# A change to a kernel

A Trainium2 kernel in raw Bass. Each change is traced through the code before it is run; then its result is given, and at the end why.

## The inputs

From the reference program:

~~~python
kernel_name = 'mk_gnn_resnorm_d1_gnn_r8_82d4e1'
~~~

The reference program's inputs, by name, type and shape:

~~~text
x: float32 [12500, 128]
src: int32 [200000]
dst: int32 [200000]
edge_attr_42: float32 [200000, 42]
edge_weight: float32 [200000]
node_vec: float32 [12500]
L0_gnn_w_rel1: float32 [10, 128, 128]
L0_gnn_root1: float32 [128, 128]
L0_gnn_b1: float32 [128]
L0_gnn_w_rel2: float32 [10, 128, 128]
L0_gnn_root2: float32 [128, 128]
L0_gnn_b2: float32 [128]
~~~

## The kernel

This version passes the check below. Parts that the changes do not touch are left out, as marked.

~~~python
import concourse.bass as bass
from concourse import mybir
from contextlib import ExitStack
F32 = mybir.dt.float32
BF16 = mybir.dt.bfloat16
I32 = mybir.dt.int32
U32 = mybir.dt.uint32
ALU = mybir.AluOpType
ACT = mybir.ActivationFunctionType
AX = mybir.AxisListType
N = 12500
E = 200000
C = 128
R = 10
MSG = 42
TYPE0 = 16
P = 128
GT = 8
# ... lines 19 to 29 left out
NBLOCK = -(-N // P)
# ... lines 31 to 45 left out
def general_path(nc, ctx, branch_sems, x, src, dst, edge_attr, w_rel1, root1, b1, w_rel2, root2, b2, out, table1, table2,
# ... lines 47 to 49 left out
    with mem:
        def sb(name, shape, dt=F32):
            return mem.enter_context(nc.sbuf_tensor("g_" + name, shape, dt))
        def sem(name):
            shared = next(free, None)
            return ctx.enter_context(nc.semaphore("g_" + name)) if shared is None else shared
        ident = sb("ident", [P, P])
# ... lines 57 to 90 left out
        x_in = sb("x_in", [P, XR, C])
        h_s = sb("h_s", [P, 2, P])
        y_out = sb("y_out", [P, 2, RC])
        rows = sb("rows", [P, U, GT, C])
        wall = [rows[:, 0:2, :, :].rearrange("p s j c -> p (s j) c")[:, 0:R, :], sb("wall1", [P, R, C])]
        idx_s = sb("idx_s", [P, U, GT], U32)
        hit = sb("hit", [P, U, GT, W], BF16)
        hit_typ = sb("hit_typ", [P, U, GT, R], BF16)
# ... lines 99 to 107 left out
        S = room[:, 0:2 * GT * W].rearrange("p (q j w) -> p q j w", q=2, j=GT)
# ... lines 109 to 114 left out
        ps_agg = mem.enter_context(nc.psum_tensor("g_ps_agg", [P, 512], F32))
        ps_cnt = mem.enter_context(nc.psum_tensor("g_ps_cnt", [P, 512], F32))
        ps_y = [mem.enter_context(nc.psum_tensor(f"g_ps_y{k}", [P, 512], F32)) for k in range(3)]
# ... lines 118 to 129 left out
        attr_used = sem("attr_used")
# ... lines 131 to 139 left out
        x_loaded = [sem(f"x_loaded{r}") for r in range(XR)]
        xt_ready = sem("xt_ready")
        xt_done = sem("xt_done")
        y_ready = sem("y_ready")
        y_taken = sem("y_taken")
# ... lines 145 to 148 left out
        idx_ready = sem("idx_ready")
# ... lines 150 to 154 left out
        hit_ready = sem("hit_ready")
        cnt_ready = sem("cnt_ready")
        cnt_done = sem("cnt_done")
        S_ready = sem("S_ready")
        agg_ready = sem("agg_ready")
        agg_done = sem("agg_done")
        own = sem("own")
        held = sem("held")
# ... lines 163 to 185 left out
        def load_attr(eng, i, last=False, done=None):
# ... lines 187 to 276 left out
            def load_x(b, r):
                n = LASTN if isinstance(b, int) and b == NBLOCK - 1 else P
                sp.dma_start(x_in[0:n, r, :], x[bass.ds(b * P, n), :]).then_inc(x_loaded[r], 16)
# ... lines 280 to 365 left out
            def take_xt(b, q, n, used):
                act.wait_ge(xt_ready, b + 1)
                if used is not None:
                    act.wait_ge(root_ready, used)
                a_.copy(h_s[:, q, 0:n], ps_xt[q][:, 0:n]).then_inc(xt_done, 1)
# ... lines 371 to 407 left out
            def next_indices(l, i, s):
                act.wait_ge(agg_ready, i * U + (l * NGROUP + s + 1))
                if l == 0 and s == 0:
                    act.wait_ge(typed, i + 2)
                give_indices(i * U + (U + s), s)
            def relu(u, last=False):
                n = P + LASTN if last else 2 * P
                a_.activation(h_s[:, :, :].rearrange("p q n -> p (q n)")[:, 0:n], acc[:, bass.ds(u * (2 * P), n)],
                              ACT.Relu).then_inc(relu_done, 1)
# ... lines 417 to 445 left out
            def root_of_variance(u):
                act.wait_ge(fin_z, u + 2)
                a_.activation(std[:, :], mv[:, :, 1], ACT.Sqrt, bias=eps[:, 0:1]).then_inc(fin_std, 1)
# ... lines 449 to 474 left out
            def turn_x(w, r, n=P, first=False):
                w, r = w + r // XR, r % XR
                q = r % 2
                pe.wait_ge(x_loaded[r], w * 16 + 16)
                if not first:
                    pe.wait_ge(xt_done, w * XR + (r - 1))
                t_.transpose(ps_xt[q][:, 0:n], x_in[0:n, r, :], ident[0:n, 0:n]).then_inc(xt_ready, 1)
# ... lines 482 to 513 left out
            def count(slot):
                for j in range(GT):
                    last = t_.matmul(counts, lhsT=hit_typ[:, slot, j, :], rhs=hit[:, slot, j, :],
                                     start=(j == 0), stop=(j == GT - 1))
                return last
# ... lines 519 to 619 left out
        def general_dve(dve):
            v_ = nc.vector
            steps = [0]
            def link(ins):
                steps[0] += 1
                ins.then_inc(own, 1)
                dve.wait_ge(own, steps[0])
# ... lines 627 to 665 left out
            G_ = NGROUP
# ... lines 667 to 691 left out
            def bc1(ap, n, w):
                return ap.rearrange("p (u w) -> p u w", u=1).to_broadcast([P, n, w])
# ... lines 694 to 752 left out
            def add_counts(g):
                win = count_window(row_count, g)
                dve.wait_ge(cnt_ready, g + 1)
                dve.wait_ge(cnt_done, g + 1)
                v_.tensor_tensor(win, counts, win, ALU.add).then_inc(cnt_done, 1)
# ... lines 758 to 763 left out
            def make_S(i, s):
                return v_.tensor_tensor(S[:, s % 2, :, :], hit[:, s, :, :], bc(tiles(c_t, i * U + s), GT, W),
                                        ALU.mult)
            def add_sums(l, i, s):
                g = i * U + s
                base = dve.value_load(row_base[0:1, bass.ds(g, 1)], min_val=0, max_val=N - 1)
                dve.wait_ge(agg_ready, g + (l * NGROUP + 1))
                dve.wait_ge(agg_done, g + (l * NGROUP + 1))
                win = acc[:, bass.ds(base, W)]
                v_.tensor_tensor(win, sums, win, ALU.add).then_inc(agg_done, 1)
# ... lines 774 to 917 left out
PER = 7
LAPS = NBLOCK // PER
OCTS = 2 * NBLOCK
QUADS = 2 * OCTS
TPAD = 8 * OCTS
# ... lines 923 to 930 stand in the diff
HALFT = E - FULLT * P
NATF = (CHUNKS - 1) * P
OFFMAX = QWIN - TWIN
TOPMAX = RN - QWIN - 3 * P
# ... lines 935 to 939 left out
def gnn_kernel(nc, x, src, dst, edge_attr, w_rel1, root1, b1, w_rel2, root2, b2, out, table1, table2,
               type_row, row_scratch):
    ctx = ExitStack()
    with ctx:
        def sb(name, shape, dt=F32):
            return ctx.enter_context(nc.sbuf_tensor(name, shape, dt))
        def ps(name):
            return ctx.enter_context(nc.psum_tensor(name, [P, 512], F32))
        def sem(name):
            return ctx.enter_context(nc.semaphore(name))
# ... lines 950 to 955 left out
        turned = sem("turned")
# ... lines 957 to 963 left out
        held = sem("held")
# ... lines 965 to 967 left out
        attr_used = sem("attr_used")
        typ_step = sem("typ_step")
        typ_ready = sem("typ_ready")
        typ_turned = sem("typ_turned")
        typ_taken = sem("typ_taken")
# ... lines 973 to 981 stand in the diff
        fold_read = sem("fold_read")
        fold_done = sem("fold_done")
        x_loaded = [sem(f"x_loaded{k}") for k in range(PER)]
        xt_ready = sem("xt_ready")
        xt_taken = sem("xt_taken")
        rc_turned = sem("rc_turned")
        rc_step = sem("rc_step")
        rc_done = sem("rc_done")
        y_ready = sem("y_ready")
        y_taken = sem("y_taken")
# ... lines 992 to 998 left out
        fin_std = sem("fin_std")
# ... lines 1000 to 1007 stand in the diff
            nc, ctx, branch_sems, x, src, dst, edge_attr, w_rel1, root1, b1, w_rel2, root2, b2, out, table1, table2,
            type_row, row_scratch)
        ident = sb("ident", [P, P])
        iota_c = sb("iota_c", [P, TCOL])
# ... lines 1012 to 1015 left out
        spread = sb("spread", [P, 16, GT])
# ... lines 1017 to 1024 stand in the diff
        nat_d = sb("nat_d", [P, CHUNKS, P])
        nat_r = sb("nat_r", [P, CHUNKS, P])
        idx_t = sb("idx_t", [P, TPAD], U32)
# ... lines 1028 to 1036 stand in the diff
        flag_i = sb("flag_i", [1, 1], I32)
        sorted_p = sb("sorted_p", [P, 1])
# ... lines 1039 to 1041 left out
        typ_p = sb("typ_p", [P, 2 * GT])
# ... lines 1043 to 1051 stand in the diff
        rc_s = sb("rc_s", [P, R])
        rc_all = sb("rc_all", [P, NBLOCK * R])
        wall = [sb(f"wall{l}", [P, R, C]) for l in range(2)]
        root = [sb(f"root{l}", [P, C]) for l in range(2)]
        x_in = sb("x_in", [P, PER, C])
        xt_s = sb("xt_s", [P, P])
        prod = sb("prod", [P, R + 4, C])
        z_s = sb("z_s", [P, C])
        h_s = sb("h_s", [P, C])
        o_s = sb("o_s", [P, C])
        stats = sb("stats", [P, 6])
        mv = sb("mv", [P, 2])
# ... lines 1064 to 1073 stand in the diff
        def laps(eng, singly=1):
            for start, end in [(0, 1), (1, LAPS - singly), *((n, n + 1) for n in range(LAPS - singly, LAPS))]:
                if end - start == 1:
                    yield start, start == 0, end == LAPS
# ... lines 1078 to 1088 left out
        def bc1(ap, n, w):
            return ap.rearrange("p (u w) -> p u w", u=1).to_broadcast([P, n, w])
# ... lines 1091 to 1137 left out
        def _(sp):
# ... lines 1139 to 1157 left out
            def load_x(l, b, k):
                n = block_rows(b)
                ap = (x, htab)[l]
                sp.dma_start(x_in[0:n, k, :], ap[bass.ds(b * P, n), :]).then_inc(x_loaded[k], 16)
# ... lines 1162 to 1169 left out
            for k in range(PER):
                load_x(0, k, k)
            sp.wait_ge(flags_done, 1)
            fast = sp.value_load(flag_i[0:1, 0:1], min_val=0, max_val=1)
            with sp.If(fast < 1):
# ... lines 1175 to 1180 stand in the diff
                    sp.dma_start(htab[bass.ds(b * P, n), :], h_s[0:n, :]).then_inc(h_saved, 16)
                for i, first, last in laps(sp, singly=2):
                    for k in range(PER):
                        s = i * PER + k
                        if not last:
                            sp.wait_ge(attr_used, s + 1)
# ... lines 1187 to 1198 stand in the diff
                for k in range(PER):
                    load_x(1, k, k)
                def load_resid(b):
                    n = block_rows(b)
                    sp.wait_ge(red_done, b + NBLOCK)
                    sp.dma_start(prod[0:n, R + 2, :], x[bass.ds(b * P, n), :]).then_inc(resid_in, 16)
                def save_out(b):
                    n = block_rows(b)
                    sp.wait_ge(fin_out, b + 1)
                    sp.dma_start(out[bass.ds(b * P, n), :], o_s[0:n, :]).then_inc(out_saved, 16)
# ... lines 1209 to 1221 stand in the diff
                sp.wait_ge(out_saved, 16 * NBLOCK)
        @blk.scalar
        def _(act):
            a_ = nc.scalar
# ... lines 1226 to 1247 left out
            with act.If(fast > 0):
                def give_indices(col, slot):
                    a_.copy(idx_s[:, slot, :], idx_t[:, bass.ds(col * GT, GT)]).then_inc(idx_ready, 1)
                def next_indices(l, i, o, last):
                    g = i * (2 * PER) + o
                    if last and o >= PER:
                        if l == 0:
                            act.wait_ge(agg_ready, g * 2 + 2)
                            give_indices(o - PER, o % PER)
                    else:
                        act.wait_ge(agg_ready, g * 2 + (l * QUADS + 2))
# ... lines 1259 to 1269 stand in the diff
                        act.wait_ge(h_saved, b * 16)
                    a_.activation(h_s[:, :], z_s[:, :], ACT.Relu).then_inc(relu_done, 1)
                def root_of_variance(b):
                    act.wait_ge(fin_z, b + 1)
                    a_.activation(std[:, :], mv[:, 1:2], ACT.Sqrt, bias=eps[:, 0:1]).then_inc(fin_std, 1)
                def take_block(l, b, at):
                    bb = b + l * NBLOCK
                    act.wait_ge(rc_done, bb + 1)
                    if not (l == 0 and isinstance(b, int) and b == 0):
                        act.wait_ge(red_done, bb)
                    for q in range(3):
                        act.wait_ge(y_ready, bb * 3 + (q + 1))
                        for c in range(min(4, R - 4 * q)):
                            r = 4 * q + c
# ... lines 1284 to 1318 stand in the diff
            pe.wait_ge(consts_done, NCONST)
            for n, nat in enumerate((nat_s, nat_r)):
                pe.wait_ge(nat_ready, n + 1)
                for q, bank in enumerate(tp_bank):
                    if n:
                        pe.wait_ge(turn_taken, q + 1)
                    for c in range(min(4, CHUNKS - 4 * q)):
                        ins = t_.transpose(bank[:, c * P:(c + 1) * P], nat[:, 4 * q + c, :], ident[:, :])
# ... lines 1327 to 1335 left out
            with pe.If(fast > 0):
                def turn_types(s):
                    pe.wait_ge(typ_ready, s + 1)
                    for h in range(2):
                        ins = t_.matmul(ps_misc[:, h * GT:(h + 1) * GT], lhsT=typ_a[:, h, :], rhs=pick[:, :],
                                        start=True, stop=True)
                    ins.then_inc(typ_turned, 1)
                def offsets(g):
                    _, off = nc.values_load_multi_w_load_instructions(
# ... lines 1345 to 1438 stand in the diff
            steps = [0]
            def link(ins):
                steps[0] += 1
                ins.then_inc(own, 1)
                dve.wait_ge(own, steps[0])
            v_.memset(nat_s[:, CHUNKS - 1, :].bitcast(I32), 0).then_inc(pad_set, 1)
# ... lines 1445 to 1451 left out
            for q, bank in enumerate(tp_bank):
                n = min(4 * P, TPAD - 4 * P * q)
                dve.wait_ge(turned, q + 1)
                ins = v_.tensor_copy(idx_t[:, 4 * P * q:4 * P * q + n], bank[:, 0:n])
                ins.then_inc(turn_taken, 1)
            dve.wait_ge(turn_taken, 4)
            dve.sem_inc(idx_done, 1)
            dve.wait_ge(dst_in, 48)
# ... lines 1460 to 1470 stand in the diff
                dve.wait_ge(turned, 4 + q + 1)
                v_.tensor_copy(rel_t[:, 4 * P * q:4 * P * q + n], bank[:, 0:n]).then_inc(turn_taken, 1)
            dve.wait_ge(turn_taken, 8)
            link(v_.memset(rel_t[:, TILES:TPAD], PADDST))
# ... lines 1475 to 1518 left out
            for c in range(1, 4):
                link(v_.tensor_tensor(fourth[:, :], fourth[:, :], ident[:, 32 * c:32 * c + R], ALU.add))
            link(v_.tensor_tensor(p16[:, 8:16], p16[:, 8:16], p16[:, 0:8], ALU.mult))
# ... lines 1522 to 1528 stand in the diff
                                   *((s, 16) for s in attr_in + x_loaded), *((s, 16 * GT) for s in rows_in)):
                    dve.wait_ge(done, full)
# ... lines 1531 to 1539 stand in the diff
                    dve.wait_ge(attr_in[k], full)
                    a = attr[:, k, :, TYPE0:TYPE0 + R]
                    v_.tensor_reduce(out=amax[:, :], in_=a, op=ALU.max, axis=AX.X).then_inc(typ_step, 1)
                    dve.wait_ge(typ_step, s * 3 + 1)
                    v_.tensor_tensor(ahit[:, :, :], a, bc(amax[:, :], 2 * GT, R), ALU.is_equal).then_inc(attr_used, 1)
                    dve.wait_ge(attr_used, s + 1)
# ... lines 1546 to 1552 left out
                    for h in range(2):
                        t8 = typ_p[:, h * GT:(h + 1) * GT].rearrange("p (u j) -> p u j", u=1).to_broadcast([P, 16, GT])
                        ins = v_.scalar_tensor_tensor(out=typ_a[:, h, :].rearrange("p (a j) -> p a j", j=GT), in0=t8,
                                                      scalar=-float(R), in1=spread[:, :, :], op0=ALU.add, op1=ALU.mult)
                    ins.then_inc(typ_ready, 1)
                def take_types(s):
                    cols = bass.ds(s * (2 * GT), 2 * GT)
                    dve.wait_ge(typ_turned, s + 1)
                    v_.tensor_copy(typ_t[:, cols], ps_misc[:, 0:2 * GT])
                    v_.scalar_tensor_tensor(out=comb_t[:, cols], in0=rel_t[:, cols], scalar=float(R),
                                            in1=ps_misc[:, 0:2 * GT], op0=ALU.mult, op1=ALU.add
                                            ).then_inc(typ_taken, 1)
                def make_hits(g, sl):
                    cols = bass.ds(g * GT, GT)
                    v_.tensor_tensor(hit[:, sl, :, :], bc1(iota_w, GT, TWIN), bc(rel_t[:, cols], GT, TWIN),
                                     ALU.is_equal)
# ... lines 1569 to 1578 stand in the diff
                        pos_i[0:1, bass.ds(g * 2, 2)], engines=(DVE_,), min_val=0, max_val=RN - 1,
                        skip_runtime_bounds_check_because=IN_RANGE)
                    return pos
                def tile_places(g):
                    _, off = nc.values_load_multi_w_load_instructions(
# ... lines 1584 to 1608 stand in the diff
                    over, begin = ring[:, :, RN:RING], ring[:, :, 0:QWIN]
                    v_.tensor_tensor(cnt_ring[:, 0:QWIN], cnt_ring[:, 0:QWIN], cnt_ring[:, RN:RING], ALU.add)
                    v_.tensor_tensor(begin, begin, over, ALU.add).then_inc(fold_read, 1)
                    dve.wait_ge(fold_read, n + 1)
# ... lines 1613 to 1632 stand in the diff
                    dve.wait_ge(y_taken, bb * 3 + 6)
                    if l == 0:
                        if not (isinstance(b, int) and b == 0):
# ... lines 1636 to 1642 left out
                    v_.tensor_reduce(out=z_s[:, :], in_=prod[:, lo:hi, :].rearrange("p r o -> p o r"), op=ALU.add,
                                     axis=AX.X).then_inc(red_done, 1)
# ... lines 1645 to 1650 left out
                def normalise(b):
# ... lines 1652 to 1659 left out
                dve.wait_ge(bias_in, 32)
# ... lines 1661 to 1669 stand in the diff
                    for i, first, last in laps(dve):
# ... lines 1671 to 1715 stand in the diff
_INS = ['x', 'src', 'dst', 'edge_attr_42', 'L0_gnn_w_rel1', 'L0_gnn_root1', 'L0_gnn_b1',
# ... lines 1717 to 1736 left out
~~~

## The check

Each version is built for the chip and then run in the instruction-level simulator with its race detector on. The run must end, and the outputs must be finite and agree with the reference within bounds. A version can fail by a data race, a semaphore race, a deadlock, NaN or inf, wrong values, a read of memory that it has not written, or a refusal by the build. The simulator fills memory that was never written with NaN and refuses most reads of bytes that still belong to an earlier tile.

## Change 1, to the kernel above

~~~diff
--- before.py
+++ after.py
@@ -923,8 +923,10 @@
 CHUNKS = -(-TILES // P)
 TWIN = 14
 TCOL = TWIN * R
-QWIN = 51
+QWIN = 44
 QCOL = QWIN * R
+CCOL = QCOL
+RCOL = CCOL + 4 * TWIN
 RN = PER * P
 RING = RN + QWIN
 FULLT = E // P
@@ -973,9 +975,7 @@
         idx_ready = sem("idx_ready")
         rows_in = [sem(f"rows_in{k}") for k in range(PER)]
         hit_ready = sem("hit_ready")
-        cnt_ready = sem("cnt_ready")
-        cnt_half = sem("cnt_half")
-        cnt_taken = sem("cnt_taken")
+        cnt_step = sem("cnt_step")
         S_ready = sem("S_ready")
         agg_ready = sem("agg_ready")
         agg_taken = sem("agg_taken")
@@ -1000,8 +1000,7 @@
         fin_out = sem("fin_out")
         out_saved = sem("out_saved")
         NCONST = 10
-        branch_sems = [attr_used, typ_step, typ_ready, typ_turned, typ_taken, idx_ready, hit_ready, cnt_ready,
-                       cnt_half, cnt_taken, S_ready, agg_ready, agg_taken, fold_read, fold_done, xt_ready, xt_taken, rc_turned,
+        branch_sems = [attr_used, typ_step, typ_ready, typ_turned, typ_taken, idx_ready, hit_ready, cnt_step, S_ready, agg_ready, agg_taken, fold_read, fold_done, xt_ready, xt_taken, rc_turned,
                        rc_step, rc_done, y_ready, y_taken, ring_zeroed, red_done, relu_done, h_saved, resid_in,
                        fin_step, fin_z, fin_std, fin_out, out_saved]
         general_pool, general_sp, general_act, general_pe, general_dve = general_path(
@@ -1017,8 +1016,12 @@
         zero_b = sb("zero_b", [P, 512], BF16)
         zero_f = sb("zero_f", [P, 1])
         eps = sb("eps", [P, 1])
-        step_row = sb("step_row", [1, NBLOCK])
-        lap_row = sb("lap_row", [1, QUADS])
+        S = sb("S", [P, PER, GT, TCOL])
+        spare = S[:, :, :, :].rearrange("p a j c -> p (a j c)")
+        at = 2 * GT * TCOL
+        first_t, last_t, row_u = (spare[0:1, at + n * TPAD:at + (n + 1) * TPAD] for n in range(3))
+        lap_row = spare[0:1, at + 3 * TPAD:at + 3 * TPAD + QUADS]
+        step_row = spare[0:1, at + 3 * TPAD + QUADS:at + 3 * TPAD + QUADS + NBLOCK]
         iota_r = iota_c[:, 0:R]
         iota_w = iota_c[:, 0:TWIN]
         nat_s = sb("nat_s", [P, CHUNKS, P])
@@ -1028,9 +1031,6 @@
         rel_t = sb("rel_t", [P, TPAD])
         typ_t = sb("typ_t", [P, TPAD])
         comb_t = sb("comb_t", [P, TPAD])
-        first_t = sb("first_t", [1, TPAD])
-        last_t = sb("last_t", [1, TPAD])
-        row_u = sb("row_u", [1, TPAD])
         off_i = sb("off_i", [1, TPAD], I32)
         pos_i = sb("pos_i", [1, QUADS], I32)
         flag = sb("flag", [1, 8])
@@ -1043,9 +1043,8 @@
         typ_a = sb("typ_a", [P, 2, P], BF16)
         idx_s = sb("idx_s", [P, PER, GT], U32)
         rows = sb("rows", [P, PER, GT, C])
-        S = sb("S", [P, 2, GT, TCOL])
-        hit = sb("hit", [P, 2, GT, TWIN], BF16)
-        hit_typ = sb("hit_typ", [P, 2, GT, 32], BF16)
+        hit = sb("hit", [P, PER, GT, TWIN], BF16)
+        hit_typ = sb("hit_typ", [P, PER, GT, 32], BF16)
         ring = sb("ring", [P, R, RING])
         cnt_ring = sb("cnt_ring", [P, RING])
         fourth = sb("fourth", [P, R])
@@ -1064,10 +1063,8 @@
         std = sb("std", [P, 1])
         rstd = sb("rstd", [P, 1])
         PLANES = [(0, R + 2), (1, R + 4)]
-        ps_agg = [ps(f"ps_agg{q}") for q in range(2)]
+        ps_agg = [ps(f"ps_agg{q}") for q in range(4)]
         ps_y = [ps(f"ps_y{k}") for k in range(3)]
-        ps_iota = ps("ps_iota")
-        ps_cnt = ps("ps_cnt")
         ps_misc = ps("ps_misc")
         tp_bank = [*ps_y, ps_misc]
         htab = table2[0:N, :]
@@ -1175,6 +1172,11 @@
                 sp.wait_ge(clean, 1)
                 general_sp(sp)
             with sp.If(fast > 0):
+                def x_turned(l, b):
+                    if isinstance(b, int) and b == 0:
+                        sp.wait_ge(xt_ready, l + 1)
+                    else:
+                        sp.wait_ge(y_ready, b * 3 + l * (NBLOCK * 3))
                 def save_h(b):
                     n = block_rows(b)
                     sp.wait_ge(relu_done, b + 1)
@@ -1187,12 +1189,12 @@
                             if not isinstance(i, int):
                                 sp.sem_inc(held, 1)
                             load_attr(s + PER, k, last=isinstance(s, int) and s + PER == NBLOCK - 1)
-                        if not (first and k == 0):
-                            if not (last and k > 0):
-                                sp.wait_ge(xt_ready, s)
-                                load_x(0, s + (PER - 1), (k - 1) % PER)
-                        if not (first and k < 2):
-                            save_h(s - 2)
+                        if not (first and k == 0) and not (last and k > 0):
+                            x_turned(0, s - 1)
+                            load_x(0, s + (PER - 1), (k - 1) % PER)
+                        if not (first and k < 3):
+                            save_h(s - 3)
+                save_h(NBLOCK - 3)
                 save_h(NBLOCK - 2)
                 save_h(NBLOCK - 1)
                 sp.wait_ge(h_saved, 16 * NBLOCK)
@@ -1209,13 +1211,15 @@
                 for i, first, last in laps(sp):
                     for k in range(PER):
                         s = i * PER + k
-                        if not (first and k == 0):
-                            if not (last and k > 0):
-                                sp.wait_ge(xt_ready, s + NBLOCK)
-                                load_x(1, s + (PER - 1), (k - 1) % PER)
-                            load_resid(s - 1)
+                        if not (first and k == 0) and not (last and k > 0):
+                            x_turned(1, s - 1)
+                            load_x(1, s + (PER - 1), (k - 1) % PER)
                         if not (first and k < 2):
-                            save_out(s - 2)
+                            load_resid(s - 2)
+                        if not (first and k < 3):
+                            save_out(s - 3)
+                load_resid(NBLOCK - 2)
+                save_out(NBLOCK - 3)
                 load_resid(NBLOCK - 1)
                 save_out(NBLOCK - 2)
                 save_out(NBLOCK - 1)
@@ -1259,11 +1263,9 @@
                         if not isinstance(i, int):
                             act.sem_inc(held, 1)
                         give_indices(g + PER, o % PER)
-                def take_xt(l, b):
-                    act.wait_ge(xt_ready, b + (l * NBLOCK + 1))
-                    if not (l == 0 and isinstance(b, int) and b == 0):
-                        act.wait_ge(y_ready, b * 3 + l * NBLOCK * 3)
-                    a_.copy(xt_s[:, :], ps_misc[:, P:2 * P]).then_inc(xt_taken, 1)
+                def take_first_x(l):
+                    act.wait_ge(xt_ready, l + 1)
+                    a_.copy(xt_s[:, :], ps_y[2][:, 3 * C:4 * C]).then_inc(xt_taken, 1)
                 def relu(b):
                     act.wait_ge(red_done, b + 1)
                     if not (isinstance(b, int) and b == 0):
@@ -1284,35 +1286,32 @@
                             ins = a_.activation(prod[:, 2 + r, :], ps_y[q][:, c * C:(c + 1) * C], ACT.Copy,
                                                 scale=rc_s[:, r:r + 1])
                         if q == 2:
+                            if not (isinstance(b, int) and b == NBLOCK - 1):
+                                a_.copy(xt_s[:, :], ps_y[2][:, 3 * C:4 * C])
                             ins = a_.copy(prod[:, 1, :], ps_y[2][:, 2 * C:3 * C])
                         ins.then_inc(y_taken, 1)
                     a_.copy(ring[:, :, at * P:(at + 1) * P], zero_f[:, 0:1].rearrange("p (a u) -> p a u", a=1)
                             .to_broadcast([P, R, P])).then_inc(ring_zeroed, 1)
+                def finish(l, b):
+                    if l == 0:
+                        relu(b)
+                    else:
+                        root_of_variance(b)
                 for l in range(2):
+                    take_first_x(l)
                     for i, first, last in laps(act):
                         for k in range(PER):
                             s = i * PER + k
                             next_indices(l, i, 2 * k, last)
-                            if not (first and k == 0):
-                                take_xt(l, s - 1)
+                            if not (first and k < 3):
+                                finish(l, s - 3)
+                            next_indices(l, i, 2 * k + 1, last)
                             if not (first and k < 2):
-                                if l == 0:
-                                    relu(s - 2)
-                                else:
-                                    root_of_variance(s - 2)
-                            next_indices(l, i, 2 * k + 1, last)
-                            if not (first and k == 0):
-                                take_block(l, s - 1, (k - 1) % PER)
-                    take_xt(l, NBLOCK - 1)
-                    if l == 0:
-                        relu(NBLOCK - 2)
-                    else:
-                        root_of_variance(NBLOCK - 2)
-                    take_block(l, NBLOCK - 1, (NBLOCK - 1) % PER)
-                    if l == 0:
-                        relu(NBLOCK - 1)
-                    else:
-                        root_of_variance(NBLOCK - 1)
+                                take_block(l, s - 2, (k - 2) % PER)
+                    finish(l, NBLOCK - 3)
+                    for b in (NBLOCK - 2, NBLOCK - 1):
+                        take_block(l, b, b % PER)
+                        finish(l, b)
         @blk.tensor
         def _(pe):
             t_ = nc.tensor
@@ -1345,94 +1344,88 @@
                         off_i[0:1, bass.ds(g * GT, GT)], engines=(PE_,), min_val=0, max_val=OFFMAX,
                         skip_runtime_bounds_check_because=IN_RANGE)
                     return off
-                def count(g, sl):
-                    pe.wait_ge(hit_ready, g + 1)
-                    pe.wait_ge(cnt_taken, g + 1)
-                    for h in range(2):
-                        ins = t_.matmul(ps_cnt[:, h * 64:h * 64 + 4 * TWIN],
-                                        lhsT=hit_typ[:, sl, 4 * h:4 * h + 4, :].rearrange("p c r -> p (c r)"),
-                                        rhs=hit[:, sl, 4 * h:4 * h + 4, :].rearrange("p c w -> p (c w)"),
-                                        start=True, stop=True)
-                    ins.then_inc(cnt_ready, 1)
-                def aggregate(l, i, o, off, last):
+                def turn_counts(bank, at, k):
+                    return t_.matmul(bank[:, at:at + R], lhsT=cnt_ring[:, k * P:(k + 1) * P], rhs=fourth[:, :],
+                                     start=True, stop=True)
+                def count(bank, sl, h):
+                    t_.matmul(bank[:, CCOL:RCOL],
+                              lhsT=hit_typ[:, sl, 4 * h:4 * h + 4, :].rearrange("p c r -> p (c r)"),
+                              rhs=hit[:, sl, 4 * h:4 * h + 4, :].rearrange("p c w -> p (c w)"),
+                              start=True, stop=True)
+                def aggregate(l, i, o, off, last, rc=None):
                     g = i * (2 * PER) + (l * OCTS + o)
                     pe.wait_ge(S_ready, g + 1)
                     pe.wait_ge(rows_in[o % PER], rows_there(l, i, o, last))
                     for h in range(2):
+                        bank = ps_agg[o % 2 * 2 + h]
                         pe.wait_ge(agg_taken, g * 2 + (h + 1))
-                        t_.matmul(ps_agg[h][:, 0:QCOL], lhsT=zero_b[:, 0:P], rhs=zero_b[:, 0:QCOL],
+                        if l == 0:
+                            if h == 0:
+                                pe.wait_ge(hit_ready, g + 1)
+                            count(bank, o % PER, h)
+                            if h == 0 and rc is not None:
+                                pe.wait_ge(agg_taken, rc[1] + 4)
+                                turn_counts(bank, RCOL, rc[0])
+                        t_.matmul(bank[:, 0:QCOL], lhsT=zero_b[:, 0:P], rhs=zero_b[:, 0:QCOL],
                                   start=True, stop=False)
                         for c in range(4):
                             j = 4 * h + c
-                            ins = t_.matmul(ps_agg[h][:, bass.ds(off[j] * R, TCOL)], lhsT=rows[:, o % PER, j, :],
-                                            rhs=S[:, o % 2, j, :], start=False, stop=(c == 3))
+                            ins = t_.matmul(bank[:, bass.ds(off[j] * R, TCOL)], lhsT=rows[:, o % PER, j, :],
+                                            rhs=S[:, o % PER, j, :], start=False, stop=(c == 3))
                         ins.then_inc(agg_ready, 1)
-                def turn_x(l, b, k, types=None):
-                    pe.wait_ge(x_loaded[k], (b - k) // PER * 16 + (l * LAPS + 1) * 16 if isinstance(b, int) else
-                               l * LAPS * 16 + types[1] * 16 + 16)
-                    pe.wait_ge(xt_taken, b + (l * NBLOCK + 1))
-                    if l == 0 and types[0] is not None:
-                        pe.wait_ge(typ_taken, types[0])
-                    t_.transpose(ps_misc[:, P:2 * P], x_in[:, k, :], ident[:, :]).then_inc(xt_ready, 1)
-                def turn_counts(b, k, octs):
-                    pe.wait_ge(xt_taken, b + 2)
-                    pe.wait_ge(cnt_taken, octs + 1)
-                    pe.sem_inc(held, 1)
-                    t_.matmul(ps_misc[:, 300:300 + R], lhsT=cnt_ring[:, k * P:(k + 1) * P], rhs=fourth[:, :],
-                              start=True, stop=True).then_inc(rc_turned, 1)
-                def transform(l, b, k, quads):
+                def turn_x(k, there):
+                    pe.wait_ge(x_loaded[k], there)
+                    return t_.transpose(ps_y[2][:, 3 * C:4 * C], x_in[:, k, :], ident[:, :])
+                def transform(l, b, k, quads, there=None):
                     bb = b + l * NBLOCK
-                    pe.wait_ge(agg_taken, quads + (l * QUADS + 2))
+                    pe.wait_ge(agg_taken, quads + (l * QUADS + 4))
                     for q in range(3):
                         pe.wait_ge(y_taken, bb * 3 + (q + 1))
+                        if q == 2 and there is not None:
+                            turn_x((k + 1) % PER, there)
                         for c in range(min(4, R - 4 * q)):
                             r = 4 * q + c
                             ins = t_.matmul(ps_y[q][:, c * C:(c + 1) * C], lhsT=ring[:, r, k * P:(k + 1) * P],
                                             rhs=wall[l][:, r, :], start=True, stop=True)
                         if q == 2:
-                            pe.wait_ge(xt_taken, bb + 2)
+                            if isinstance(b, int) and b == 0:
+                                pe.wait_ge(xt_taken, l + 1)
                             ins = t_.matmul(ps_y[q][:, 2 * C:3 * C], lhsT=xt_s[:, :], rhs=root[l][:, :],
                                             start=True, stop=True)
                         ins.then_inc(y_ready, 1)
                 for l in range(2):
                     if l == 0:
                         turn_types(0)
+                        pe.wait_ge(typ_taken, 1)
+                        turn_types(1)
                     else:
                         pe.wait_ge(rc_done, NBLOCK)
+                        pe.wait_ge(y_taken, NBLOCK * 3 + 3)
+                    turn_x(0, l * (LAPS * 16) + 16).then_inc(xt_ready, 1)
                     pe.wait_ge(weights_in[l], 32)
                     for i, first, last in laps(pe):
                         for k in range(PER):
                             s = i * PER + k
-                            more = l == 0 and not (last and k == PER - 1)
-                            if more:
-                                if first and k < 2:
-                                    pe.wait_ge(typ_taken, s + 1)
-                                else:
-                                    pe.wait_ge(rc_done, s - 1)
-                                turn_types(s + 1)
-                            elif l == 0:
-                                pe.wait_ge(rc_done, s - 1)
-                            for h in range(2):
-                                o = 2 * k + h
-                                off = offsets(i * (2 * PER) + o)
-                                if l == 0:
-                                    count(i * (2 * PER) + o, o % 2)
-                                aggregate(l, i, o, off, last)
-                                if h == 0 and not (first and k == 0):
-                                    turn_x(l, s - 1, (k - 1) % PER,
-                                           (s + 2 if more else s + 1, i if k > 0 else i - 1))
-                            if not (first and k == 0):
-                                if k == 1 and not first:
-                                    pe.wait_ge(fold_done, i + l * (LAPS - 1))
-                                if l == 0:
-                                    turn_counts(s - 1, (k - 1) % PER, s * 2 + 1)
-                                transform(l, s - 1, (k - 1) % PER, s * 4 + 2)
-                    if l == 0:
-                        pe.wait_ge(rc_done, NBLOCK - 1)
-                    turn_x(l, NBLOCK - 1, PER - 1, (None, LAPS - 1))
-                    if l == 0:
-                        turn_counts(NBLOCK - 1, PER - 1, OCTS)
-                    transform(l, NBLOCK - 1, PER - 1, QUADS)
+                            behind = not (first and k < 2)
+                            if l == 0 and not (last and k >= PER - 2):
+                                pe.wait_ge(typ_taken, s + 2)
+                                turn_types(s + 2)
+                            if k == 2 and not first:
+                                pe.wait_ge(fold_done, i + l * (LAPS - 1))
+                            off = offsets(i * (2 * PER) + 2 * k)
+                            aggregate(l, i, 2 * k, off, last, ((k - 2) % PER, s * 4 - 2) if behind else None)
+                            if behind:
+                                transform(l, s - 2, (k - 2) % PER, s * 4 - 2,
+                                          (i if k > 0 else i - 1) * 16 + (l * LAPS * 16 + 16))
+                            off = offsets(i * (2 * PER) + 2 * k + 1)
+                            aggregate(l, i, 2 * k + 1, off, last)
+                    for b in (NBLOCK - 2, NBLOCK - 1):
+                        if l == 0:
+                            pe.wait_ge(agg_taken, QUADS + 4)
+                            if b == NBLOCK - 1:
+                                pe.wait_ge(rc_done, b)
+                            turn_counts(ps_misc, 300, b % PER).then_inc(rc_turned, 1)
+                        transform(l, b, b % PER, QUADS, (l + 1) * LAPS * 16 if b < NBLOCK - 1 else None)
         @blk.vector
         def _(dve):
             v_ = nc.vector
@@ -1460,11 +1453,10 @@
             link(v_.tensor_copy(nat_d[:, :, :], nat_d[:, :, :].bitcast(I32)))
             v_.tensor_tensor(nat_r[:, :, :], nat_d[:, :, :], nat_d[:, :, 0:1].to_broadcast([P, CHUNKS, P]),
                              ALU.subtract).then_inc(nat_ready, 1)
-            rising = S[:, :, :, :].rearrange("p a j c -> p (a j c)")[:, 0:CHUNKS * (P - 1)]
+            rising = spare[:, 0:CHUNKS * (P - 1)]
             rising = rising.rearrange("p (k c) -> p k c", k=CHUNKS)
             link(v_.tensor_tensor(rising, nat_d[:, :, 1:P], nat_d[:, :, 0:P - 1], ALU.is_ge))
-            link(v_.tensor_reduce(out=sorted_p[:, 0:1], in_=S[:, :, :, :].rearrange("p a j c -> p (a j c)")
-                                  [:, 0:CHUNKS * (P - 1)], op=ALU.min, axis=AX.X))
+            link(v_.tensor_reduce(out=sorted_p[:, 0:1], in_=spare[:, 0:CHUNKS * (P - 1)], op=ALU.min, axis=AX.X))
             dve.sem_inc(nat_ready, 1)
             for q, bank in enumerate(tp_bank):
                 n = min(4 * P, TPAD - 4 * P * q)
@@ -1522,7 +1514,6 @@
             link(v_.tensor_reduce(out=pm[:, 0:1], in_=p16[:, 8:16], op=ALU.add, axis=AX.X))
             link(v_.tensor_scalar(spread[:, :, :], bc(iota_c[:, 0:16], 16, GT), pm[:, 0:1], -1.0, ALU.is_equal,
                                   ALU.mult))
-            link(v_.tensor_copy(ps_iota[:, 0:TCOL], iota_c[:, :]))
             fast = dve.value_load(flag_i[0:1, 0:1], min_val=0, max_val=1)
             with dve.If(fast < 1):
                 for done, full in ((weights_in[0], 32), (weights_in[1], 32), (bias_in, 32), (ring_clear, 1),
@@ -1531,9 +1522,7 @@
                 dve.sem_inc(clean, 1)
                 general_dve(dve)
             with dve.If(fast > 0):
-                dve.sem_inc(agg_taken, 2)
-                dve.sem_inc(cnt_taken, 1)
-                dve.sem_inc(xt_taken, 1)
+                dve.sem_inc(agg_taken, 4)
                 dve.sem_inc(y_taken, 3)
                 dve.sem_inc(ring_zeroed, 4)
                 def make_types(s, use, k, full):
@@ -1569,10 +1558,8 @@
                     v_.tensor_tensor(hit_typ[:, sl, :, 0:R],
                                      bc1(iota_r, GT, R), bc(typ_t[:, cols], GT, R), ALU.is_equal
                                      ).then_inc(hit_ready, 1)
-                def make_S(l, g, sl):
-                    if not (l == 0 and isinstance(g, int) and g < 2):
-                        dve.wait_ge(agg_ready, g * 2 + (l * QUADS - 2))
-                    v_.tensor_tensor(S[:, sl, :, :], bc1(ps_iota[:, 0:TCOL], GT, TCOL),
+                def make_S(g, sl):
+                    v_.tensor_tensor(S[:, sl, :, :], bc1(iota_c[:, :], GT, TCOL),
                                      bc(comb_t[:, bass.ds(g * GT, GT)], GT, TCOL), ALU.is_equal).then_inc(S_ready, 1)
                 def places(g):
                     _, pos = nc.values_load_multi_w_load_instructions(
@@ -1584,25 +1571,34 @@
                         off_i[0:1, bass.ds(g * GT, GT)], engines=(DVE_,), min_val=0, max_val=OFFMAX,
                         skip_runtime_bounds_check_because=IN_RANGE)
                     return off
-                def add_counts(g, pos, off):
+                def add_counts(q, bank, h, pos, off):
+                    dve.wait_ge(cnt_step, q)
+                    for c in range(4):
+                        win = cnt_ring[32 * c:32 * c + R, bass.ds(pos[h] + off[4 * h + c], TWIN)]
+                        at = CCOL + c * TWIN
+                        ins = v_.tensor_tensor(win, bank[32 * c:32 * c + R, at:at + TWIN], win, ALU.add)
+                    ins.then_inc(cnt_step, 1)
+                def take_counts(b, k, turned):
+                    cols = bass.ds(b * R, R)
+                    v_.tensor_scalar(rc_all[:, cols], turned, 1.0, None, ALU.max).then_inc(rc_step, 1)
+                    v_.memset(cnt_ring[:, k * P:(k + 1) * P], 0.0)
+                    dve.wait_ge(rc_step, b * 2 + 1)
+                    v_.reciprocal(rc_all[:, cols], rc_all[:, cols]).then_inc(rc_step, 1)
+                def add_oct(l, i, o, behind, k):
+                    g = i * (2 * PER) + o
+                    pos = places(g)
+                    off = tile_places(g) if l == 0 else None
                     for h in range(2):
-                        if h == 0:
-                            dve.wait_ge(cnt_ready, g + 1)
-                            dve.wait_ge(cnt_taken, g + 1)
-                        else:
-                            dve.wait_ge(cnt_half, g + 1)
-                        for c in range(4):
-                            win = cnt_ring[32 * c:32 * c + R, bass.ds(pos[h] + off[4 * h + c], TWIN)]
-                            at = h * 64 + c * TWIN
-                            ins = v_.tensor_tensor(win, ps_cnt[32 * c:32 * c + R, at:at + TWIN], win, ALU.add)
-                        ins.then_inc(cnt_taken if h else cnt_half, 1)
-                def add_sums(l, g, pos):
-                    for h in range(2):
-                        q = g * 2 + (l * QUADS + h)
+                        q = g * 2 + h
+                        bank = ps_agg[o % 2 * 2 + h]
+                        dve.wait_ge(agg_taken, q + (l * QUADS + 4))
+                        dve.wait_ge(agg_ready, q + (l * QUADS + 1))
+                        if l == 0:
+                            add_counts(q, bank, h, pos, off)
+                            if h == 0 and behind is not None:
+                                take_counts(behind, (k - 2) % PER, bank[:, RCOL:RCOL + R])
                         win = ring[:, :, bass.ds(pos[h], QWIN)]
-                        dve.wait_ge(agg_taken, q + 2)
-                        dve.wait_ge(agg_ready, q + 1)
-                        v_.tensor_tensor(win, ps_agg[h][:, 0:QCOL].rearrange("p (n r) -> p r n", r=R), win, ALU.add
+                        v_.tensor_tensor(win, bank[:, 0:QCOL].rearrange("p (n r) -> p r n", r=R), win, ALU.add
                                          ).then_inc(agg_taken, 1)
                 def fold(l, i):
                     n = i + (l * (LAPS - 1) - 1)
@@ -1613,20 +1609,12 @@
                     v_.memset(cnt_ring[:, RN:RING], 0.0)
                     v_.memset(over, 0.0).then_inc(fold_done, 1)
                     dve.wait_ge(fold_done, n + 1)
-                def reciprocals(l, b, k):
+                def give_reciprocals(l, b):
                     bb = b + l * NBLOCK
                     dve.wait_ge(y_taken, bb * 3 + 3)
-                    cols = bass.ds(b * R, R)
                     if l == 0:
-                        dve.wait_ge(rc_turned, b + 1)
-                        v_.tensor_scalar(rc_s[:, :], ps_misc[:, 300:300 + R], 1.0, None, ALU.max).then_inc(rc_step, 1)
-                        dve.wait_ge(rc_step, b * 2 + 1)
-                        v_.reciprocal(rc_s[:, :], rc_s[:, :]).then_inc(rc_step, 1)
                         dve.wait_ge(rc_step, b * 2 + 2)
-                        v_.memset(cnt_ring[:, k * P:(k + 1) * P], 0.0)
-                        v_.tensor_copy(rc_all[:, cols], rc_s[:, :]).then_inc(rc_done, 1)
-                    else:
-                        v_.tensor_copy(rc_s[:, :], rc_all[:, cols]).then_inc(rc_done, 1)
+                    v_.tensor_copy(rc_s[:, :], rc_all[:, bass.ds(b * R, R)]).then_inc(rc_done, 1)
                 def add_up(l, b):
                     bb = b + l * NBLOCK
                     lo, hi = PLANES[l]
@@ -1661,9 +1649,12 @@
                 make_types(0, 0, 0, 16)
                 make_types(1, 0, 1, 16)
                 take_types(0)
+                make_types(2, 0, 2, 16)
                 dve.wait_ge(typ_taken, 1)
-                make_hits(0, 0)
-                make_S(0, 0, 0)
+                for o in range(2):
+                    make_hits(o, o)
+                    make_S(o, o)
+                take_types(1)
                 for l in range(2):
                     if l == 1:
                         dve.wait_ge(ring_zeroed, NBLOCK + 4)
@@ -1671,45 +1662,45 @@
                         for k in range(PER):
                             s = i * PER + k
                             if k == 1 and not first:
-                                dve.wait_ge(agg_taken, s * 4 + (l * QUADS + 2))
+                                dve.wait_ge(agg_taken, s * 4 + (l * QUADS + 4))
                                 if l == 0:
-                                    dve.wait_ge(cnt_taken, s * 2 + 1)
+                                    dve.wait_ge(cnt_step, s * 4)
                                 fold(l, i)
+                            if l == 0:
+                                dve.wait_ge(typ_taken, s + 2 if not (last and k == PER - 1) else NBLOCK)
+                                if not (last and k >= PER - 2):
+                                    take_types(s + 2)
                             for h in range(2):
                                 o = 2 * k + h
-                                g = i * (2 * PER) + o
-                                end = last and o == 2 * PER - 1
-                                if not end:
-                                    if h and l == 0:
-                                        dve.wait_ge(typ_taken, s + 2)
+                                g = i * (2 * PER) + o + 2
+                                if not (last and k == PER - 1):
                                     if l == 0:
-                                        make_hits(g + 1, (o + 1) % 2)
-                                    make_S(l, g + 1, (o + 1) % 2)
+                                        make_hits(g, (o + 2) % PER)
+                                    make_S(g, (o + 2) % PER)
                                 elif l == 0:
-                                    make_S(1, 0, 0)
-                                if h == 0 and l == 0 and not (last and k == PER - 1):
-                                    take_types(s + 1)
-                                pos = places(g)
-                                if l == 0:
-                                    add_counts(g, pos, tile_places(g))
+                                    make_S(h, h)
                                 if h == 0:
                                     dve.wait_ge(ring_zeroed, s + (l * NBLOCK + 1))
-                                add_sums(l, g, pos)
+                                add_oct(l, i, o, s - 2 if h == 0 and not (first and k < 2) else None, k)
                                 if h == 0:
-                                    if l == 0 and not (last and k >= PER - 2):
-                                        ahead, full = (k + 2) % PER, (k + 2) // PER
-                                        tail = isinstance(i, int) and i * PER + k + 2 == NBLOCK - 1
-                                        make_types(s + 2, None, ahead, (i + full) * 16 + (32 if tail else 16))
                                     if not (first and k < 2):
-                                        add_up(l, s - 2)
-                            if not (first and k == 0):
-                                reciprocals(l, s - 1, (k - 1) % PER)
-                            if l == 1 and not (first and k < 2):
-                                normalise(s - 2)
-                    add_up(l, NBLOCK - 2)
-                    if l == 1:
-                        normalise(NBLOCK - 2)
-                    reciprocals(l, NBLOCK - 1, PER - 1)
+                                        give_reciprocals(l, s - 2)
+                                    if l == 0 and not (last and k >= PER - 3):
+                                        ahead, full = (k + 3) % PER, (k + 3) // PER
+                                        tail = isinstance(i, int) and i * PER + k + 3 == NBLOCK - 1
+                                        make_types(s + 3, None, ahead, (i + full) * 16 + (32 if tail else 16))
+                                    if not (first and k < 3):
+                                        add_up(l, s - 3)
+                            if l == 1 and not (first and k < 3):
+                                normalise(s - 3)
+                    for b in (NBLOCK - 2, NBLOCK - 1):
+                        if l == 0:
+                            dve.wait_ge(rc_turned, b - (NBLOCK - 3))
+                            take_counts(b, b % PER, ps_misc[:, 300:300 + R])
+                        give_reciprocals(l, b)
+                        add_up(l, b - 1)
+                        if l == 1:
+                            normalise(b - 1)
                     add_up(l, NBLOCK - 1)
                     if l == 1:
                         normalise(NBLOCK - 1)
~~~

### Trace

1. The hunks in order.
   - Constants: QWIN goes from 51 to 44, and CCOL and RCOL are new.
   - Semaphores: `cnt_ready`, `cnt_half` and `cnt_taken` become `cnt_step`; `branch_sems` follows.
   - `S` grows to 7 slots, and `first_t`, `last_t`, `row_u`, `lap_row` and `step_row` become views of it.
   - `hit` and `hit_typ` grow to 7 slots.
   - PSUM: four `ps_agg` banks; `ps_iota` and `ps_cnt` go.
   - SP: `x_turned` replaces the `xt_ready` waits, and saves and residual loads lag one block more.
   - ACT: `take_first_x`, an `xt_s` copy inside `take_block`, and `take_block` one block later.
   - PE: counts and turned counts go into the aggregation bank, and x transposes into `ps_y[2][:, 3*C:4*C]`.
   - DVE: `add_oct`, `take_counts`, `give_reciprocals`, with hits and S built two octs ahead.

2. Sizes. NBLOCK = 98, LAPS = 14, OCTS = 196, QUADS = 392, TPAD = 1568, CHUNKS = 13.
   - The views start at 2*8*140 = 2240 and end at 2240 + 3*1568 + 392 + 98 = 7434, within 7840. `rising` takes 1651 columns, below 2240. The first fast writes of S are slots 0 and 1, below 2240. Slot 2 is written in block 0, after the flags are settled.
   - SBUF growth is 22400 + 1120 + 2560, less 18816 + 1960 + 308, which is 4996 bytes. Some allocations are left out, so the total cannot be formed.
   - PSUM is 4 + 3 + 1 = 8 banks of 2 KiB, exactly the memory.

3. Bank layout: sums take columns 0 to 440, counts 440 to 496, turned counts 496 to 506, all inside 512. Do the `start=True` writes destroy the counts? The Trainium skill's PSUM page says `first_mm` clears bits over the bank and not data. The zero matmul over `bank[:, 0:QCOL]` comes last of the starts and sets the bits for the four accumulations. The counts stay as data.

4. Reuse of aggregation banks. Quad q uses bank q % 4. PE waits `agg_taken >= q + 1`; with the initial 4, this means quad q-4 is taken. DVE reads counts, turned counts and sums before that quad's increment. `cnt_step` runs 0, 1, 2 with q, matching `dve.wait_ge(cnt_step, q)`. The banks hold.

5. S and hit slots. The old `agg_ready` wait in `make_S` is gone. Slot (o+2) % 7 was last read by oct g-5 when oct g is about to be added. DVE has already waited `agg_ready` for oct g-1 in `add_oct`. At the end of layer 0, slots 0 and 1 were last used by octs 189 and 190, also consumed. Initialisation of columns 10 to 31 of `hit_typ` is in left-out lines.

6. Types. PE turns 0, waits `typ_taken` 1, turns 1, then at s = 0 waits 2 and turns 2. DVE makes 0 and 1, takes 0, makes 2, takes 1, then takes 2 at s = 0. The middle trip waits `typ_taken` s+2 and turns s+2. No cycle appears, and `ps_misc` is rewritten only after its previous read.

7. Counts turned for block s-2: PE waits `rc[1] + 4` = 4s+2, so quads through 4s-3 are in `cnt_ring`, the same reach as the old block-late wait. At k = 2 of a later lap `fold_done` is waited before the aggregate. The `cnt_ring` memset follows DVE's `agg_ready` wait. In the tail, `rc_turned` is 1 for block 96 and 2 for 97, and PE's second write waits `rc_done` 97. Closed.

8. Ring zeroing: at block s DVE needs `ring_zeroed >= s+1`, so blocks through s-4 are clear; the slots ahead of s, up to s+3, are safe. ACT clears s-4 at its step s-2, so no cycle follows.

9. x in the steady state. `transform(b)` waits `y_taken` 3b+3, which ACT gives after `take_block(b-1)` has copied `xt_s`. Then `turn_x` overwrites the last 128 columns of `ps_y[2]`, and the last matmul of that q gives `y_ready`. ACT copies the new x after that. For b of 1 to 96 every pair is ordered. SP's `x_turned` uses `y_ready` 3b, after `transform(b-1)` turned x of b.

10. The first trip, b = 0, layer 0. PE issues `turn_x(0, ...)` with `xt_ready` += 1. ACT then runs `a_.copy(xt_s[:, :], ps_y[2][:, 3 * C:4 * C]).then_inc(xt_taken, 1)`. What keeps PE's second transpose behind that read?
    - At s = 2 PE enters `transform(0, 0, 0, 6, 16)`. At q = 2 it waits `y_taken >= 3`, which `dve.sem_inc(y_taken, 3)` already met without ACT.
    - Next comes `turn_x((k + 1) % PER, there)`, which waits only `x_loaded[1] >= 16` and writes `ps_y[2][:, 3 * C:4 * C]`.
    - `pe.wait_ge(xt_taken, l + 1)` stands after this, in front of the root matmul.

    So the wait for ACT's read comes later in the queue than the overwrite.

11. Does another chain order it? PE's earlier waits in layer 0 are `typ_ready`, `typ_taken`, `hit_ready`, `S_ready`, `agg_taken` (all DVE), `y_taken` (met by DVE's initial 3), `rows_in` for octs 0 to 4, and weight and x loads. DVE's own waits up to oct 2 use `ring_zeroed` 1 and 2, met by its initial 4. ACT's `next_indices` after `take_first_x` supplies oct 7 and later; the first seven octs must get their indices earlier, in left-out lines. No printed signal after the ACT copy reaches PE before `turn_x`.

12. Layer 1 repeats it. PE waits `y_taken` 297 before its first `turn_x`, which covers layer 0 only. ACT's `take_first_x(1)` follows. `transform` at b = 0 asks `y_taken` 297 again, already met, and overwrites. DVE's `ring_zeroed` 101 at s = 2 is covered by layer 0's 102.

13. Remaining places. ACT's `finish(s-3)` needs `add_up(s-3)`, which needs `take_block(s-3)` from ACT step s-1. SP's `load_resid(s-2)` needs `red_done` of s-3, and `save_out(s-3)` follows. Neither forms a cycle. With OFFMAX 30 the tile offsets average 24 at the fourth tile; the test that selects the path is left out.

14. Forecast: the first fault met is expected to be the unordered pair in step 10, ACT's read of the first x in `ps_y[2]` against PE's transpose of the second x into the same bytes and bank. In time the read will usually have finished long before, so values would likely be right, but no printed wait orders the two. A race detector that follows semaphores should report it. The residual doubt is an ordering through left-out lines, or a detector that looks only at overlap in time.

Verdict before the run: it fails with a data race (chance of passing: 27 in 100).

### Result

The version failed with a data race.

~~~text
PsumBankConflict: PSUM bank conflict (core 0): PE WRITE(ps_y2) and the earlier Activation READ(ps_y2) both use PSUM bank 6, partitions 0-31, and nothing orders them: the earlier instruction is Activation instruction #10 and engine PE is only synchronized with Activation instructions through #9.
Prior Instruction I-4581 : ACT TensorCopy wait:S[xt_ready]>=1 out=[dt.float32@xt_s_set:[[128, 128], [1, 128]]] in=[dt.float32@ps_y2_set+384:[[512, 128], [1, 128]]]  update:S[xt_taken]++1
Current Instruction I-8007 :  PE Matmult wait:S[x_loaded1]>=16 out=[dt.float32@ps_y2_set+384:[[512, 128], [1, 128]]] in=[dt.float32@ident_set:[[128, 128], [1, 128]], dt.float32@x_in_set+128:[[896, 128], [1, 128]]] start_tensor_calc=True stop_tensor_calc=True is_transpose=True tile_size=(128, 128) tile_position=(0, 0) 
~~~

## Trying a fix

Step 10 found this fault. The earlier instruction, Activation #10, is the `take_first_x` copy raising `xt_taken`; PE's I-8007 is the `x_loaded1` transpose into bank 6, with Activation known only through #9. The wait on `xt_taken` must precede `turn_x` in both layers, as step 12 requires.

~~~diff
--- before.py
+++ after.py
@@ -1382,4 +1382,6 @@
                     for q in range(3):
                         pe.wait_ge(y_taken, bb * 3 + (q + 1))
+                        if q == 2 and isinstance(b, int) and b == 0:
+                            pe.wait_ge(xt_taken, l + 1)
                         if q == 2 and there is not None:
                             turn_x((k + 1) % PER, there)
@@ -1389,6 +1391,4 @@
                                             rhs=wall[l][:, r, :], start=True, stop=True)
                         if q == 2:
-                            if isinstance(b, int) and b == 0:
-                                pe.wait_ge(xt_taken, l + 1)
                             ins = t_.matmul(ps_y[q][:, 2 * C:3 * C], lhsT=xt_s[:, :], rhs=root[l][:, :],
                                             start=True, stop=True)
~~~

At block 0 of each layer PE now waits for ACT's copy before the second transpose, and the root matmul stays behind the same wait. ACT's copy needs only `xt_ready` l + 1, which PE gave before, so no cycle forms and every count stays as it was. Later blocks remain ordered by `y_taken`. The remaining risk is a second fault in left-out lines or in the shifted types, ring and residual traffic; the printed counts there close. Chance of passing: 80 in 100.

The patched version passed the check.

The run confirms that the moved wait closes the reported pair and that no further fault shows in either layer; the patched version was not run on a chip. The patch cures the fault. PE now also holds the block-0 matmuls into `ps_y[2]` behind ACT's copy, which the shared bank requires anyway, so no needed overlap is given up. Every part of the change stays, and the printed code shows no other place to mend.

## Why change 1 failed

The deciding rule, that two engines' accesses to one PSUM bank and quadrant need an order between them, is in the message. The Trainium skill's PSUM page says two engines in one bank and quadrant at once raise `PSUM_COLLISION`, so the chip hazard is real. Both also touch the same columns, so a late ACT copy could take the second x in place of the first. Whether these two would overlap in time is not run: ACT is likely done several octs earlier.

Before change 1, `turn_x` itself waited `xt_taken` before transposing; the change deleted that.

The trace in hindsight. The forecast was right. Step 10 decided it, with the exact buffer, columns and missing order; step 11 ruled out another chain on the printed lines, and the message bears it out. Recounted: 4996 bytes of SBUF growth, columns 440, 496 and 506, `transform(0, 0, 0, 6, 16)`, `y_taken` 297 and `ring_zeroed` 101 against 102 all hold. Step 11's indices of the first seven octs and step 5's `hit_typ` columns rested on left-out lines; the first run shows that no left-out line orders the pair in layer 0, and the patched version's pass shows no fault from the `hit_typ` columns. Step 12's repeat in layer 1 was not reached by the failing run; the patched version orders it by `xt_taken` 2. Step 14's doubt about a detector that looks only at overlap in time is settled: the message objects that "nothing orders them".

To carry over. When a write moves into a PSUM bank that another engine reads, check every block, the first of each layer included, for an order from the previous read to the new write: a wait on the writer's queue ahead of the write, direct or through other engines, that counts that read and is not already met by an initial increment or by an earlier layer's counts.
